# A change to a kernel

A Trainium2 kernel in raw Bass for eight cores. Each change is traced through the code before it is run; then its result is given, and at the end why.

## The inputs

The reference program's inputs, by name, type and shape, before any split over the cores:

~~~text
x: float32 [8, 128, 256]
ctx_2048: float32 [8, 128, 256]
mask_BxS2_bk0: bool [8, 128]
L0_xattn_W_qkv: float32 [768, 256]
L0_xattn_W_o: float32 [256, 256]
L0_xattn_beta_q: float32 []
L0_xattn_beta_k: float32 []
L0_xattn_gate: float32 []
L0_xattn_log_tau: float32 []
L0_ffn_gate_w: float32 [256, 8]
L0_ffn_w1: float32 [8, 256, 128]
L0_ffn_b1: float32 [8, 128]
L0_ffn_w2: float32 [8, 128, 256]
L0_ffn_b2: float32 [8, 256]
L0_ffn_shared_w1: float32 [256, 256]
L0_ffn_shared_b1: float32 [256]
L0_ffn_shared_w2: float32 [256, 256]
L0_ffn_shared_b2: float32 [256]
L1_xattn_Wq: float32 [256, 256]
L1_xattn_Wk: float32 [256, 256]
L1_xattn_Wv: float32 [256, 256]
L1_ffn_gate_w: float32 [8, 256]
L1_ffn_w1: float32 [8, 256, 176]
L1_ffn_w3: float32 [8, 256, 176]
L1_ffn_w2: float32 [8, 176, 256]
L1_ffn_sw1: float32 [256, 352]
L1_ffn_sw3: float32 [256, 352]
L1_ffn_sw2: float32 [352, 256]
L2_ffn_router_w: float32 [64, 256]
L2_ffn_gate_up_proj: float32 [64, 128, 256]
L2_ffn_down_proj: float32 [64, 256, 64]
L2_ffn_shared_gate_w: float32 [64, 256]
L2_ffn_shared_up_w: float32 [64, 256]
L2_ffn_shared_down_w: float32 [256, 64]
L2_ffn_shared_expert_gate_w: float32 [1, 256]
L3_xattn_Wh: float32 [2, 128, 128]
L3_xattn_wg_w: float32 [256, 256]
L3_xattn_wo_w: float32 [256, 256]
L3_xattn_gn_gamma: float32 [256]
L3_xattn_gn_beta: float32 [256]
L3_ffn_w_gate: float32 [256, 8]
L3_ffn_w_gate_up: float32 [8, 256, 256]
L3_ffn_w_down: float32 [8, 128, 256]
L3_ffn_w_sh_gate_up: float32 [256, 1024]
L3_ffn_w_sh_down: float32 [512, 256]
~~~

## The kernel

This version passes the check below. Parts that the changes do not touch are left out, as marked.

~~~python
from contextlib import ExitStack
import concourse.bass as bass
from concourse import mybir
F32 = mybir.dt.float32
F32R = mybir.dt.float32r
U8 = mybir.dt.uint8
ALU = mybir.AluOpType
ACT = mybir.ActivationFunctionType
AX = mybir.AxisListType
P = 128
D = 256
K = D // P
CORES = 8
B = 8
SQ = P // B
T = B * P
LN_EPS = 1e-5
RMS_EPS = 1e-6
GN_EPS = 1e-3
HEADS1 = 32
HD1 = D // HEADS1
G4 = 4 * HD1
GROUPS1 = D // G4
PAIR = 2 * SQ
STEP = 3 * SQ
HALF = HEADS1 // K
ROWS = P // 2
QUART = HALF // 2
TASKS = [(0, 1, True), (1, 1, True), (2, 1, True), (4, 1, False), (3, 1, True), (5, 1, False), (6, 2, False)]
# ... lines 30 to 36 stand in the diff
NEG = -3.0e38
class Ffn:
    def __init__(self, experts, unit, shared, gate_rows, top, up, act, widths, shared_last=False):
        self.experts, self.gate_rows, self.top, self.up, self.act = experts, gate_rows, top, up, act
        rows = [(unit, e) for e in range(experts)]
        rows = rows + [(shared, experts)] if shared_last else [(shared, None)] + rows
        edges = [sum(u for u, _ in rows[:i]) for i in range(len(rows) + 1)]
        self.groups, at = [], 0
        for width in widths:
            cut = [(max(a, at), min(b, at + width), e) for a, b, (_, e) in zip(edges, edges[1:], rows)]
            self.groups.append(Group(up, at, width, [(a - at, b - a, e) for a, b, e in cut if b > a]))
            at += width
        assert at == edges[-1]
class Group:
    def __init__(self, up, first, width, segments):
        self.up, self.first, self.width, self.segments = up, first, width, segments
        self.chunks = [(a, min(P, width - a)) for a in range(0, width, P)]
        self.down_at = up * K * width
        self.down_cols = len(self.chunks) * D
        self.cols = self.down_at + self.down_cols
FFN = [
    Ffn(8, 128, 256, 8, 2, 1, ACT.Gelu, [256, 512, 384, 128]),
    Ffn(8, 176, 352, 8, 2, 2, ACT.Silu, [352, 512, 512, 256, 128]),
    Ffn(64, 64, 64, 65, 8, 2, ACT.Silu, [512] * 7 + [384, 192], shared_last=True),
    Ffn(8, 128, 512, 8, 2, 2, ACT.Silu, [512, 512, 384, 128]),
]
GROUPS = [g for f in FFN for g in f.groups]
BASE = [sum(len(f.groups) for f in FFN[:n]) for n in range(len(FFN) + 1)]
MAXW = 512
DOWNW = max(g.down_cols for g in GROUPS)
SPLIT0 = BASE[1]
POOL_SPLIT = [BASE[1], BASE[1] + 1, BASE[1] + 2]
# ... lines 69 to 77 stand in the diff
_at = WHT_AT + K * P
for _f in FFN:
    GATE_AT.append(_at)
    _at += K * _f.gate_rows
REST_W = _at
F0_HIDDEN = sum(g.width for g in FFN[0].groups)
EARLY = 2 * K * D + 2 * K * D + F0_HIDDEN + 5 * B * HEADS1
RING, HIGHS = 12800, 8192
EARLY_AT = RING - EARLY
KF_AT = HIGHS - K * T - B * D
def places(sizes, room):
    spans, at = [], 0
    for n in sizes:
        at = 0 if at + n > room else at
        spans.append((at, at + n))
        at += n
    over = [max([j for j in range(i) if spans[j][0] < b and spans[j][1] > a], default=None) for i, (a, b) in enumerate(spans)]
    return spans, over
RING_SPANS, RING_OVER = places([g.down_at for g in GROUPS], RING)
HIGH_SPANS, HIGH_OVER = places([g.down_at for g in GROUPS[SPLIT0:]], HIGHS)
LATER_LOADS = sorted([(RING_OVER[g], 0, g) for g in range(11, len(GROUPS))] + [(g - DOWN_SLOTS + 2, 1, g) for g in range(8, len(GROUPS))])
SPLIT_BLOCKS = [2 * n + 1 for n in range(1, len(FFN))]
def program(nc, x_in, ident_in, coef_in, attn0_in, ctx_t, ctx_n, kv_in, rest_in, mask_in, b1_in, b2_in,
            gamma_in, beta_in, decay_in, headmask_in, w_in, out):
    with ExitStack() as ctx:
        def sb(name, shape, dt=F32):
            return ctx.enter_context(nc.sbuf_tensor(name, shape, dt))
        def sem(name):
# ... lines 106 to 120 left out
        kv_w = sb_early("kv_w", [P, K, 2 * D])
        kss, k_a, k_b, k_h, k_y = (sb_early(n, [P, B * HEADS1]) for n in ("kss", "k_a", "k_b", "k_h", "k_y"))
# ... lines 123 to 128 left out
        kf = turned_keys.enter_context(nc.sbuf_tensor("kf", [P, B, D], F32))
# ... lines 130 to 134 left out
        cn = sb("cn", [P, B, D + 1])
# ... lines 136 to 151 left out
        qd = sb("qd", [P, K, B * STEP])
        ed = sb("ed", [P, B * STEP])
# ... lines 154 to 156 left out
        with nc.sbuf_tensor("ksq", [P, B, D], F32) as ksq:
            pass
        v3 = sb("v3", [P, B, D])
# ... lines 160 to 162 left out
        vo = sb("vo", [P, B, GROUPS1, 2 * G4])
        qsq, qn = sb("qsq", [P, D]), sb("qn", [P, D])
        qss, q_y, q_a, q_b, q_h = (sb(n, [P, HEADS1]) for n in ("qss", "q_y", "q_a", "q_b", "q_h"))
        minus_means, wo_means = sb("minus_means", [P, B]), sb("wo_means", [P, K])
# ... lines 167 to 177 left out
        qx = phase1.enter_context(nc.sbuf_tensor("qx", [P, K, B // 2, QUART, 2 * SQ], F32))
# ... lines 179 to 187 left out
        ps = ctx.enter_context(nc.psum_tensor("ps", [P, 8, 512], F32))
# ... lines 189 to 208 left out
        v3_ps, v3_ready, diag_zero = sem("v3_ps"), sem("v3_ready"), sem("diag_zero")
# ... lines 210 to 214 left out
        kv_ps, kf_ready, vo_ready, ksq_ready = sem("kv_ps"), sem("kf_ready"), sem("vo_ready"), sem("ksq_ready")
        kt_ps, kt_ready = sem("kt_ps"), sem("kt_ready")
        vals_ps, sk_ready, mixed_out = sem("vals_ps"), sem("sk_ready"), [sem("mixed_out0"), sem("mixed_out1")]
# ... lines 218 to 247 left out
        def halves_of(g):
            n = GROUPS[g].down_at
            return (0, n // 2), (n // 2, n)
        def loaded(g):
            return up_loaded[g % UP_SEMS], 16 * (g // UP_SEMS + 1)
        def lows(g):
            return len([i for i in range(SPLIT0, g + 1) if i not in POOL_SPLIT])
        def pool_lows(g):
            return len([i for i in range(SPLIT0, g + 1) if i in POOL_SPLIT])
        def row_spans(group):
            full = sum(P for _, size in group.chunks if size == P)
            spans = [(group.width - full, slice(full, full + P))] if full < group.width else []
            return spans + ([(P, slice(0, full))] if full else [])
        def xt_count(block):
            return block + 1 if block < 4 else block
        def keys(b):
            return slice(b * P, (b + 1) * P)
        def batches(j):
            b, n, _ = TASKS[j]
            return slice(b, b + n)
        def tasks_for(first, end):
            return max(j for j, (b, n, _) in enumerate(TASKS) if b < end and b + n > first) + 1
        def with_values(j):
            return len([t for t in TASKS[:j + 1] if t[2]])
        def own(windows):
            if len(windows.shape) == 3:
                return windows.rearrange("p k (b t) -> p k b t", t=STEP)[:, :, :, 0:SQ]
            return windows.rearrange("p (b t) -> p b t", t=STEP)[:, :, 0:SQ]
# ... lines 276 to 281 stand in the diff
        def mixed(c, r):
            return (rr[:, c, r, :, :].rearrange("p h (b t) -> p h b t", t=SQ),
                    ps[:, 4 + 2 * c + r, :].rearrange("p (b h t) -> p h b t", b=B, h=4))
        LAST_UNIT = len(UNITS) - 1
        def unit_heads(u):
            return [slice(0, QUART), slice(QUART, HALF)] if u == LAST_UNIT else [slice(0, HALF)]
        def score_banks(u):
            return 2 * (u % 2)
        def mixes(c, r):
            return 4 * c + 4 + (r if c == K - 1 else 0)
        B1_BANKS = [(0, slice(1024, F0_HIDDEN)), (1, slice(0, 512)), (4, slice(512, 1024))]
        GATE_BANK, UP_BANK, HT_BANK, Y_BANK, X_BANK = 0, 2, 4, 6, 7
# ... lines 294 to 300 stand in the diff
            sp.dma_start(x[:, :], x_in).then_inc(ld_x, 16)
            sp.dma_start(ident[:, :], ident_in).then_inc(ld_ident, 16)
            sp.dma_start(attn0_w[:, 0, :, :].rearrange("p k d -> p (k d)"), attn0_in[:, 0:K * D]).then_inc(ld_a0, 16)
            for k in range(K):
                sp.dma_start(ct[:, k, :], ctx_t[k * P:(k + 1) * P, :]).then_inc(ld_ct[k], 16)
            for k in range(K):
                sp.dma_start(kv_w[:, k, :], kv_in[:, k * 2 * D:(k + 1) * 2 * D]).then_inc(ld_kv[k], 16)
            sp.dma_start(cn[:, :, 0:D], ctx_n.rearrange("b p d -> p b d")).then_inc(ld_cn, 16)
            sp.dma_start(attn0_w[:, 1, :, :].rearrange("p k d -> p (k d)"), attn0_in[:, K * D:2 * K * D]).then_inc(ld_wo, 16)
            sp.dma_start(rest_w[:, GATE_AT[0]:], rest_in[:, GATE_AT[0]:]).then_inc(ld_gates, 16)
            KV_AT = EARLY_AT + 2 * K * D + F0_HIDDEN
            def load_up(g):
                n, (a, b) = GROUPS[g].down_at, RING_SPANS[g]
                if RING_OVER[g] is not None:
                    sp.wait_ge(up_ps, RING_OVER[g] + 1)
                if b > EARLY_AT:
                    sp.wait_ge(y_ps, 1)
                if b > EARLY_AT + 2 * K * D:
                    sp.wait_ge(z_ready, SPLIT0)
                if b > KV_AT:
                    sp.wait_ge(vals_ps, 2)
                if b > KV_AT + 2 * K * D:
                    sp.wait_ge(sk_ready, 2 * len(UNITS) if b > RING - B * HEADS1 else 1)
                sp.dma_start(weights(g, 0, n), w_in[g][:, 0:n]).then_inc(loaded(g)[0], 16)
            def load_down(g):
                a, n, last = GROUPS[g].down_at, GROUPS[g].down_cols, g - DOWN_SLOTS
                if last >= 0:
                    sp.wait_ge(dn_ps, last + 1)
# ... lines 329 to 364 left out
        def _(pool):
# ... lines 366 to 377 left out
            pool.memset(vo[:, :, :, G4:2 * G4], 1.0).then_inc(const_ready, 1)
# ... lines 379 to 389 left out
            pool.wait_ge(kt_ps, B // 2)
# ... lines 391 to 399 left out
        def _(pe):
            def stay_busy(steps, bank=X_BANK):
                for _ in range(steps):
                    pe.matmul(ps[:, bank, 0:P], spare[:, :], spare[:, :], start=True, stop=True)
            def turn(block):
                stay_busy(WARM_TURN[block], bank=UP_BANK + 1 if block == 2 else X_BANK)
# ... lines 406 to 413 left out
                stay_busy(WARM_TURNED[block], bank=HT_BANK + 1 if block == 3 else UP_BANK + 1)
# ... lines 415 to 417 left out
            def project(dst, w, source):
                for k in range(K):
                    last = pe.matmul(dst, source(k), w(k), start=k == 0, stop=k == K - 1)
                return last
            def own_products(dst, weights, moving, steps, ready=()):
                for k in range(steps):
# ... lines 424 to 426 left out
                    for i in range(2):
                        for b in range(i, B, 2):
# ... lines 429 to 431 left out
            def own_keys(bank, ready=()):
                return own_products(lambda rows: ps[rows, bank, 0:P], lambda k, c: qd[:, k, c],
                                    lambda k, b: ct[:, k, keys(b)], K, ready)
            def own_context(bank, width):
                return own_products(lambda rows: ps[rows, bank, 0:width], lambda _, c: ed[:, c], lambda _, b: cn[:, b, 0:width], 1)
            def residual(block):
                if block:
                    pe.wait_ge(x_added, block)
                else:
                    pe.wait_ge(ld_x, 16)
                pe.matmul(ps[:, Y_BANK, 0:D], ident[:, :], x[:, :], start=True, stop=False)
            def centred_residual(block, width):
                pe.wait_ge(xn_ready, 2 * block + 2)
                pe.matmul(ps[:, Y_BANK, 0:width], ident[:, :], xn[:, 0:width], start=True, stop=False)
            def keys_values(j, steps=range(K)):
                b, n, values = TASKS[j]
                if j == 0:
                    pe.wait_ge(b1_ready, 1)
                if j == 1:
                    pe.wait_ge(b1_ready, 3)
                if TASK_BANKS[j] in TASK_BANKS[:j]:
                    before = max(i for i in range(j) if TASK_BANKS[i] == TASK_BANKS[j])
                    pe.wait_ge(vo_ready, with_values(before))
                width = 2 * D if values else D
                for i in range(n):
                    for k in steps:
                        if j == 0:
                            pe.wait_ge(ld_kv[k], 16)
                        last = pe.matmul(ps[:, TASK_BANKS[j], i * D:i * D + width], ct[:, k, keys(b + i)], kv_w[:, k, 0:width],
                                         start=k == 0, stop=k == K - 1)
                if K - 1 in steps:
                    last.then_inc(kv_ps, 1)
            def key_turns(w):
# ... lines 465 to 475 stand in the diff
                pe.wait_ge(ones_ready, 1)
                for halves, row in ((b1_hi, b1_h), (b1_lo, b1_l)):
                    for i, (bank, c) in enumerate(B1_BANKS):
                        pe.wait_ge(halves, i + 1)
                        last = pe.matmul(ps[:, bank, 0:c.stop - c.start], ones_r[:, :], row[:, c], start=row is b1_h, stop=row is b1_l)
                        if row is b1_l:
                            last.then_inc(b1_ps, 1)
            def attend0():
                pe.wait_ge(spare_ready, 1)
                stay_busy(WARM_START)
                pe.wait_ge(ld_ident, 16)
                turn(0)
                bias_rows()
                pe.wait_ge(ld_a0, 16)
                for e in range(K):
                    for k in range(K):
                        last = pe.matmul(ps[:, Q_BANKS[e], 0:P], attn0_w[:, 0, k, e * P:(e + 1) * P], tokens(0, k),
                                         start=k == 0, stop=k == K - 1)
                    last.then_inc(q_ps[e], 1)
                pe.wait_ge(ld_ct[0], 16)
                pe.wait_ge(qd_ready[0], 1)
                own_keys(3, ready=[(ld_ct[1], 16), (qd_ready[1], 1)]).then_inc(sc_ps, 1)
                for j in SORT_TASKS:
                    keys_values(j)
                pe.wait_ge(ep_ready, 1)
                pe.transpose(ps[:, 5, 0:P], ep[:, :], ident[:, :]).then_inc(ept_ps, 1)
                keys_values(GAP_TASK, steps=[0])
# ... lines 503 to 516 left out
            def up(g):
# ... lines 518 to 520 left out
                if g < SPLIT0:
                    pe.wait_ge(*loaded(g))
                    project(ps[:, UP_BANK + g % 2, 0:group.width],
# ... lines 524 to 528 left out
                    pe.wait_ge(wup_rest, pool_lows(g))
                else:
                    pe.wait_ge(wup_lo, lows(g))
                parts = [(k, xt_h, half) for k in range(K) for half in (highs, low_halves)] + [(k, xt_l, highs) for k in range(K)]
                for m in range(2):
                    dst = ps[:, (GATE_BANK, UP_BANK)[m] + g % 2, 0:group.width]
                    for p, (k, src, half) in enumerate(parts):
                        if g in BASE and m == 0 and src is xt_l:
                            pe.wait_ge(xl_ready, BASE.index(g))
                        a = (m * K + k) * group.width
                        last = pe.matmul(dst, src[:, k, :], half(g, a, a + group.width), start=p == 0, stop=p == len(parts) - 1)
                last.then_inc(up_ps, 1)
            def hidden_turn(g):
                pe.wait_ge(h_ready, g + 1)
                if g >= 2:
                    pe.wait_ge(ht_ready, g - 1)
                for a, size in GROUPS[g].chunks:
                    last = pe.transpose(ps[0:size, HT_BANK + g % 2, a:a + P], hid[:, g % 2, a:a + size], ident[:, :])
                last.then_inc(ht_ps, 1)
            def down(g, first, last_group):
                group, slot = GROUPS[g], g % DOWN_SLOTS
                pe.wait_ge(ht_ready, g + 1)
                pe.wait_ge(down_loaded[slot], 16 * (g // DOWN_SLOTS + 1))
                for c, (a, size) in enumerate(group.chunks):
                    last = pe.matmul(ps[:, Y_BANK, 0:D], ht[0:size, g % 2, a:a + P], down_ring[0:size, slot, c * D:(c + 1) * D],
                                     start=first and c == 0, stop=last_group and c == len(group.chunks) - 1)
                last.then_inc(dn_ps, 1)
            def experts(n):
# ... lines 557 to 563 stand in the diff
                turn(2 * n + 1)
                if n == 2:
                    centred_residual(5, D)
                if n == 0:
                    pe.wait_ge(ld_gates, 16)
                project(ps[:, HT_BANK + 1, 0:f.gate_rows], lambda k: router(n, k), lambda k: tokens(2 * n + 1, k)).then_inc(lg_ps, 1)
                if n:
                    pe.wait_ge(xh_ready, n)
                for i in range(count + 2):
                    if n == 1 and i == 1:
                        pe.wait_ge(v3_ready, 2)
                    if i < count:
                        up(g0 + i)
                    if 1 <= i <= count:
                        hidden_turn(g0 + i - 1)
                    if n == 0 and i < len(TASKS_AFTER):
                        for j in TASKS_AFTER[i]:
                            keys_values(j)
                    if n == 0 and i == 0:
                        pe.wait_ge(gate_ready, 1)
                        pe.transpose(ps[0:f.experts + 1, X_BANK, 0:P], gates[:, 0:f.experts + 1], ident[:, :]).then_inc(gt_ps, 1)
                    if n == 0 and i == 1:
                        pe.wait_ge(ld_b2, 16)
                        pe.wait_ge(gt_ready, 1)
                        pe.matmul(ps[:, Y_BANK, 0:D], gt[:, :], b2[:, :], start=False, stop=False)
                    if n == 0 and i < len(TURNS_AFTER):
                        for w in TURNS_AFTER[i]:
                            key_turns(w)
                    if i >= 2:
                        down(g0 + i - 2, n == 3 and i == 2, i == count + 1)
            def values3(b):
                for h in range(2):
                    at_ = (b % 2) * D + h * P
                    last = pe.matmul(ps[:, V3_BANKS[b // 2], at_:at_ + P], ct[:, h, keys(b)],
                                     rest_w[:, WH_AT + h * P:WH_AT + (h + 1) * P], start=True, stop=True)
# ... lines 599 to 605 stand in the diff
                def values(b):
                    last = project(ps[:, 4 + (b - B // 2) // 2, b % 2 * D:(b % 2 + 1) * D], lambda k: kv_w[:, k, D:2 * D],
                                   lambda k: ct[:, k, keys(b)])
                    if b % 2:
                        last.then_inc(vals_ps, 1)
                for b in range(B // 2, B - 1):
                    values(b)
                stay_busy(WARM_QUERIES)
                pe.wait_ge(qn_ready, 1)
# ... lines 615 to 626 stand in the diff
                            rows = slice(r * ROWS, (r + 1) * ROWS)
                            last = pe.matmul(ps[:, score_banks(u) + r, t * QUART * SQ:(t + 1) * QUART * SQ], kt[rows, c, keys(2 * w + t)],
                                             qx[rows, c, w, :, t * SQ:(t + 1) * SQ], start=True, stop=True)
# ... lines 630 to 637 stand in the diff
                        if r < len(unit_heads(u)):
                            pe.wait_ge(e1_ready, u + r + 1)
                        for t in range(2):
                            b = 2 * w + t
                            for s in range(2):
                                a = t * HALF * SQ + (2 * r + s) * 4 * SQ
                                last = pe.matmul(ps[2 * G4 * s:2 * G4 * (s + 1), 4 + 2 * c + r, b * 4 * SQ:(b + 1) * 4 * SQ],
                                                 vo[:, b, 4 * c + 2 * r + s, :], e1[:, u % 4, a:a + 4 * SQ],
                                                 start=True, stop=True)
                        if r + 1 == 2 or u == LAST_UNIT:
                            last.then_inc(o1_ps, 1)
                def output_turn(c, r):
                    pe.wait_ge(mixed_out[r], c + 1)
                    for h in range(4):
                        last = pe.transpose(ps[:, 4 + 2 * c + r, h * P:(h + 1) * P], rr[:, c, r, h, :], ident[:, :])
                    last.then_inc(rrt_ps, 1)
# ... lines 654 to 663 stand in the diff
                for b in range(4):
                    values3(b)
            def attend2():
                pe.wait_ge(ld_gb, 32)
                pe.matmul(ps[:, 0, :], spare[0:1, :], gb_row[:, :], start=True, stop=True).then_inc(gb_ps, 1)
                turn(4)
                pe.wait_ge(qd_ready[0], 2)
                own_keys(4, ready=[(qd_ready[1], 2)]).then_inc(sc_ps, 1)
                for b in (4, 5):
# ... lines 673 to 680 stand in the diff
            def retain():
                for h in range(2):
# ... lines 683 to 689 stand in the diff
                pe.matmul(ps[:, 1, 0:D], xt[:, 0, :], rest(1, 0), start=True, stop=False)
                for h in range(2):
                    pe.wait_ge(qd_ready[h], 3)
                    own_products(lambda rows: ps[rows, HEAD_BANKS[h], 0:P], lambda _, c: qd[:, h, c],
                                 lambda _, b: ct[:, h, keys(b)], 1).then_inc(a_ps, 1)
                pe.matmul(ps[:, 1, 0:D], xt[:, 1, :], rest(1, 1), start=False, stop=True).then_inc(wg_ps, 1)
                for h in range(2):
                    if h == 0:
                        pe.wait_ge(ld_headmask, 16)
                    pe.wait_ge(a_ready, h + 1)
                    last = pe.matmul(ps[:, 3, h * SQ:(h + 1) * SQ], a_own[:, h * P:(h + 1) * P], headmask[:, HALF:HALF + SQ],
                                     start=True, stop=True)
                last.then_inc(at_ps, 1)
                pe.wait_ge(offset_ready, 2)
                centred_residual(6, D + 1)
                pe.wait_ge(ad_ready, 1)
                pe.wait_ge(v3_ready, 4)
                for h in range(2):
                    cols = slice(h * P, (h + 1) * P)
                    last = own_products(lambda rows: ps[rows, 4, cols], lambda _, c: qd[:, h, c], lambda _, b: v3[:, b, cols], 1)
                last.then_inc(o3_ps, 1)
                pe.wait_ge(wgb_ready, 1)
                for k in range(K):
                    last = pe.transpose(ps[:, 0, k * P:(k + 1) * P], wbet[:, k * P:(k + 1) * P], ident[:, :])
                last.then_inc(wbt_ps, 1)
                stay_busy(WARM_GROUP_NORM)
                pe.wait_ge(wo_ready, 1)
                pe.wait_ge(wbt_ready, 1)
                for k in range(K):
                    last = pe.matmul(ps[:, Y_BANK, 0:D + 1], wbet_t[:, k, :], wo_c[:, k, :], start=False, stop=k == K - 1)
                last.then_inc(shift_ps, 1)
                for k in range(K):
                    pe.wait_ge(y3_ready, k + 1)
                    pe.transpose(ps[:, TURN_BANKS[k], 0:P], yn[:, k * P:(k + 1) * P], ident[:, :]).then_inc(y3t_ps, 1)
                for k in range(K):
                    pe.wait_ge(y3t_ready[k], 1)
                    last = pe.matmul(ps[:, OUT_BANK, 0:D + 1], qt[:, k, :], wo_c[:, k, :], start=k == 0, stop=k == K - 1)
                last.then_inc(y_ps, 1)
            attend0()
            experts(0)
            attend1()
            experts(1)
            attend2()
            experts(2)
            retain()
            experts(3)
        @block_.scalar
        def _(act):
            def copy(dst, src):
                return act.activation(dst, src, ACT.Copy)
            def keys_values(j):
                b, n, values = TASKS[j]
                act.wait_ge(kv_ps, j + 1)
                copy(kf[:, batches(j), :].rearrange("p b d -> p (b d)"), ps[:, TASK_BANKS[j], 0:n * D]).then_inc(kf_ready, 1)
                if j == 0:
                    act.wait_ge(const_ready, 3)
                if values:
                    copy(vo[:, b, :, 0:G4], ps[:, TASK_BANKS[j], D:2 * D].rearrange("p (g e) -> p g e", e=G4)).then_inc(vo_ready, 1)
# ... lines 748 to 754 stand in the diff
            def x_copy(block):
                act.wait_ge(xn_ready, 2 * (block + 1))
                copy(x[:, :], ps[:, Y_BANK, 0:D]).then_inc(x_added, 1)
            def table(function):
                act.activation(unused[:, :], rms_eps[:, :], function)
            def centre(rows):
                act.wait_ge(av_ps, 1)
                act.wait_ge(means_ready, 1)
                for b in range(rows.start, rows.stop):
                    act.activation(cn[:, b, 0:D], cn[:, b, 0:D], ACT.Identity, bias=minus_means[:, b:b + 1]).then_inc(centred, 1)
            def weights_out(n):
                act.wait_ge(ept_ps, n)
                if n == 1:
                    act.wait_ge(diag_zero, 2)
                copy(own(ed[:, :]), ps[:, 5, 0:P].rearrange("p (b t) -> p b t", t=SQ)).then_inc(ed_ready, 1)
            def high_up(g, parts=(0, 1)):
                act.wait_ge(*loaded(g))
                if HIGH_OVER[g - SPLIT0] is not None:
                    act.wait_ge(up_ps, SPLIT0 + HIGH_OVER[g - SPLIT0] + 1)
                elif HIGH_SPANS[g - SPLIT0][1] > KF_AT:
                    act.wait_ge(kt_ps, B // 2)
                    act.wait_ge(ksq_ready, len(TASKS))
                for a, b in [halves_of(g)[p] for p in parts]:
                    copy(highs(g, a, b), weights(g, a, b)).then_inc(wup_hi, 1)
            def values3(w):
                act.wait_ge(v3_ps, w + 1)
                copy(v3[:, 2 * w:2 * w + 2, :], ps[:, V3_BANKS[w], :].rearrange("p (b d) -> p b d", b=2)).then_inc(v3_ready, 1)
            def experts(n):
# ... lines 783 to 786 left out
                if n == 1:
                    values3(0)
                    values3(1)
# ... lines 790 to 796 left out
                for i in range(count + 1):
# ... lines 798 to 813 left out
                    if n == 0 and i == 1:
                        centre(slice(CENTRED_FIRST, B))
                    if n == 0 and i == 0:
                        act.wait_ge(gt_ps, 1)
                        copy(gt[:, :], ps[0:f.experts + 1, X_BANK, 0:P]).then_inc(gt_ready, 1)
# ... lines 819 to 821 left out
                    if n == 0 and i < len(TURNS_AFTER):
                        for w in TURNS_AFTER[i]:
                            key_copy(w)
# ... lines 825 to 840 left out
            act.dma_start(b1_row[:, :], b1_in.rearrange("(o c) -> o c", o=1)).then_inc(ld_b1, 16)
            act.dma_start(cvec[:, :], coef_in.rearrange("(o c) -> o c", o=1).broadcast_to([P, 4])).then_inc(ld_coef, 16)
            act.wait_ge(ld_b1, 16)
            for _, c in B1_BANKS:
                copy(b1_h[:, c], b1_row[:, c]).then_inc(b1_hi, 1)
            for i, (bank, c) in enumerate(B1_BANKS):
                act.wait_ge(b1_ps, i + 1)
                copy(b1[:, c], ps[:, bank, 0:c.stop - c.start]).then_inc(b1_ready, 1)
            act.wait_ge(ld_coef, 16)
            act.activation(cwork[:, 0:1], cvec[:, 2:3], ACT.Exp, scale=-1.0)
            act.activation(cwork[:, 1:2], cvec[:, 3:4], ACT.Exp).then_inc(coef_exp, 1)
            act.wait_ge(negm_ready, 1)
            act.activation(ex[:, :], sc[:, :], ACT.Exp, bias=negm[:, :]).then_inc(ex_ready, 1)
            act.wait_ge(const_ready, 2)
            table(ACT.Gelu)
            for j in SORT_TASKS[:-1]:
                keys_values(j)
            weights_out(1)
            keys_values(SORT_TASKS[-1])
            act.wait_ge(avt_ps, 1)
            copy(avt[:, 0, :], ps[:, AV_BANKS[0], 0:P]).then_inc(av_ready[0], 1)
            centre(slice(0, CENTRED_FIRST))
            x_copy(1)
            keys_values(GAP_TASK)
            keys_values(END_TASK)
            experts(0)
            def values(i):
                b = B // 2 + 2 * i
                act.wait_ge(vals_ps, i + 1)
                copy(vo[:, b:b + 2, :, 0:G4].rearrange("p b g e -> p (b g) e"),
                     ps[:, 4 + i, :].rearrange("p (g e) -> p g e", e=G4)).then_inc(vo_ready, 1)
            first_groups(1)
            x_copy(2)
            act.wait_ge(q1_ps, 1)
            act.wait_ge(rstd_ready, 3)
# ... lines 876 to 895 stand in the diff
            act.wait_ge(gb_ps, 1)
            copy(gb[:, :], ps[:, 0, :]).then_inc(gb_ready, 1)
            table(ACT.Exp)
            act.wait_ge(negm_ready, 2)
# ... lines 900 to 909 stand in the diff
                act.activation(a_own[:, h * P:(h + 1) * P], ps[:, HEAD_BANKS[h], 0:P], ACT.Copy, scale=rstd[:, :]).then_inc(a_ready, 1)
            act.wait_ge(wg_ps, 1)
            act.activation(wr[:, :], ps[:, 1, 0:D], ACT.Relu, scale=rstd[:, :]).then_inc(wr_ready, 1)
            act.wait_ge(wbt_ps, 1)
            copy(wbet_t[:, :, :].rearrange("p k t -> p (k t)"), ps[:, 0, 0:D]).then_inc(wbt_ready, 1)
            act.wait_ge(y3t_ps, 1)
            copy(qt[:, 0, :], ps[:, TURN_BANKS[0], 0:P]).then_inc(y3t_ready[0], 1)
            act.wait_ge(shift_ps, 1)
            copy(shifted[:, :], ps[:, Y_BANK, 0:D + 1]).then_inc(shift_ready, 1)
            experts(3)
        @block_.vector
        def _(dve):
            steps = [0]
            def step(instruction):
                instruction.then_inc(dve_step, 1)
                steps[0] += 1
                return steps[0]
            def after(instruction):
                dve.wait_ge(dve_step, step(instruction))
            def moments(src):
                after(dve.bn_stats(stat[:, 0:6], src))
                after(dve.bn_aggr(mv[:, :], stat[:, 0:6]))
            def norm(block):
                done = {1: (y_ps, 1), 2: (dn_ps, BASE[1]), 4: (dn_ps, BASE[2]), 6: (dn_ps, BASE[3])}
                src = x[:, :]
                if block in done:
                    dve.wait_ge(*done[block])
                    src = ps[:, Y_BANK, 0:D]
                elif block:
# ... lines 939 to 1035 left out
            def hidden(n, g):
# ... lines 1037 to 1042 left out
                if group.up == 2 and len(group.segments) > 1 and all(n_ == size for _, n_, _ in group.segments):
# ... lines 1044 to 1046 left out
                    v = ps[:, UP_BANK + g % 2, 0:group.width]
# ... lines 1048 to 1053 left out
                for a, size, e in group.segments:
                    u = slice(a, a + size)
                    h, s, v = hid[:, g % 2, u], s_act[:, g % 2, u], ps[:, UP_BANK + g % 2, u]
                    if group.up == 1 and e is None:
                        last = dve.tensor_copy(h, s)
                    elif group.up == 1:
                        last = dve.tensor_scalar(h, s, gates[:, e:e + 1], None, ALU.mult)
                    elif e is None:
# ... lines 1062 to 1072 left out
            def experts(n):
# ... lines 1074 to 1092 left out
                if n == 0:
                    dve.wait_ge(b1_ready, 3)
                    at_ = 0
                    for i in range(count + 1):
                        if i:
                            hidden(n, g0 + i - 1)
                        if i < count:
# ... lines 1100 to 1103 left out
                            dve.scalar_tensor_tensor(zb[:, g % 2, 0:w], ps[:, UP_BANK + g % 2, 0:w], rstd[:, :], b1[:, at_:at_ + w],
# ... lines 1105 to 1129 left out
            def attend1():
# ... lines 1131 to 1165 left out
                                          norms[:, :, heads].unsqueeze(3).broadcast_to([P, 2, QUART, SQ]),
                                          ALU.mult).then_inc(sk_ready, 1)
                def mixed_copy(c, r):
                    dve.wait_ge(o1_ps, mixes(c, r))
                    dve.tensor_copy(*mixed(c, r)).then_inc(mixed_out[r], 1)
                ahead = 3
                for u in range(ahead):
                    queries(u)
                for u in range(len(UNITS)):
                    scaled(u)
                    if u + ahead < len(UNITS):
                        queries(u + ahead)
                    if u == len(UNITS) - 3:
                        mixed_copy(0, 1)
                dve.wait_ge(x_added, 2)
                def attended(c):
                    dve.wait_ge(rrt_ps, 2 * c + 2)
                    def heads(r, s):
                        parts = ps[:, 4 + 2 * c + r, s * G4:]
                        return bass.AP(tensor=parts.tensor, offset=parts.offset,
                                       ap=[list(parts.ap[0]), [2 * G4, 2], [P + HD1, 4], [1, HD1]])
                    def recips(r):
                        return r1[:, 16 * c + 8 * r:16 * c + 8 * r + 8].rearrange("p (g h) -> p g h", h=4)
                    own_cols = slice(c * P, (c + 1) * P)
                    for r in range(2):
                        last = step(dve.reciprocal(recips(r), heads(r, 1)[:, :, :, 0]))
                    dve.wait_ge(dve_step, last)
                    for r in range(2):
# ... lines 1194 to 1199 stand in the diff
                dve.bn_stats(stat[:, 0:6], x[:, 0:P])
                attended(1).then_inc(x_added, 1)
            def attend2():
                norm(4)
                dve.tensor_copy(offset, mv[:, 0:1]).then_inc(offset_ready, 1)
                diagonal(TOKEN_BANKS, xt_ps, 5)
                dve.wait_ge(rstd_ready, 5)
                after(dve.tensor_scalar(rstd_s[:, :], rstd[:, :], D ** -0.5, None, ALU.mult))
                dve.wait_ge(sc_ps, 2)
                after(dve.scalar_tensor_tensor(sc[:, :], ps[:, 4, 0:P], rstd_s[:, :], maskb[:, :], ALU.mult, ALU.add))
                dve.tensor_reduce(negm[:, :], sc[:, :], AX.X, ALU.max, negate=True).then_inc(negm_ready, 1)
                low_up(BASE[2] + 2, parts=[1])
                dve.wait_ge(ex_ready, 2)
                after(dve.tensor_reduce(esum[:, :], ex[:, :], AX.X, ALU.add))
                after(dve.reciprocal(rsum[:, :], esum[:, :]))
                after(dve.tensor_scalar(rsum[:, :], rsum[:, :], valid[:, :], None, ALU.mult))
                dve.wait_ge(y_ps, 2)
                for c in (slice(0, P), slice(P, D + 1)):
                    dve.scalar_tensor_tensor(xn[:, c], ps[:, Y_BANK, c], rsum[:, :], xn[:, c], ALU.mult, ALU.add).then_inc(xn_ready, 1)
            def retain():
                norm(6)
                dve.tensor_tensor(offset, offset, mv[:, 0:1], ALU.add).then_inc(offset_ready, 1)
                turned(6)
                diagonal(Z_BANKS, z3_ps, 1)
                after(dve.tensor_reduce(wo_means[:, :], w_out, AX.X, ALU.add))
                after(dve.tensor_scalar(wo_c[:, :, D], wo_means[:, :], 1.0 / D, None, ALU.mult))
                dve.tensor_tensor(wo_c[:, :, 0:D], w_out, wo_c[:, :, D].unsqueeze(2).broadcast_to([P, K, D]), ALU.subtract).then_inc(wo_ready, 1)
                dve.wait_ge(at_ps, 1)
# ... lines 1228 to 1230 left out
                dve.tensor_scalar(own(qd[:, :, :]), at[:, :].rearrange("p (h s) -> p h s", h=2).unsqueeze(2).broadcast_to([P, 2, B, SQ]),
# ... lines 1232 to 1278 left out
def kernel(**inputs):
# ... lines 1280 to 1334 left out
    return cat([r.results[c]["y_out"].reshape(B, SQ, D) for c in range(CORES)], axis=1)
~~~

## The check

Each version is built for the chip and then run in the instruction-level simulator with its race detector on. The run must end, and the outputs must be finite and agree with the reference within bounds. A version can fail by a data race, a semaphore race, a deadlock, NaN or inf, wrong values, a read of memory that it has not written, or a refusal by the build. The simulator fills memory that was never written with NaN and refuses most reads of bytes that still belong to an earlier tile.

## Change 1, to the kernel above

~~~diff
--- before.py
+++ after.py
@@ -30,7 +30,8 @@
 TASK_BANKS = [0, 1, 0, 4, 1, 0, 1]
 SORT_TASKS, GAP_TASK, END_TASK = [0, 1, 2], 3, 4
 TASKS_AFTER = [[5], [6]]
-TURNS_AFTER = [[], [0], [1], [2], [3]]
+TURNS_AFTER = [[], [0], [1]]
+LATE_TURNS, LATE_TURN_BANKS = [2, 3], {2: 0, 3: 1}
 CENTRED_FIRST = 5
 SUMS_AFTER = {0: (0, 3), 2: (3, 6), 3: (6, 8)}
 CLIP = 54
@@ -69,9 +70,9 @@
 UP_SEMS, DOWN_SLOTS = 8, 4
 WARM_START = 6
 WARM_SUM = [0, 0]
-WARM_TURN = [0, 0, 5, 0, 1, 1, 3, 1]
-WARM_TURNED = [1, 1, 1, 1, 1, 0, 1, 1]
-WARM_QUERIES, WARM_GROUP_NORM = 1, 2
+WARM_TURN = [0, 0, 2, 0, 1, 1, 0, 1]
+WARM_TURNED = [1, 1, 1, 1, 1, 0, 0, 1]
+WARM_QUERIES, WARM_WEIGHTS, WARM_GROUP_NORM = 1, 2, 2
 WH_AT = 3 * K * D
 WHT_AT = WH_AT + K * P
 GATE_AT = []
@@ -276,6 +277,8 @@
         def window(b):
             a = b * STEP - b % 2 * SQ
             return slice(a, a + PAIR)
+        def turned_keys_bank(w):
+            return LATE_TURN_BANKS.get(w, X_BANK)
         def pair(b):
             return slice(b // 2 * PAIR, (b // 2 + 1) * PAIR)
         UNITS = [(c, w) for c in range(K) for w in range(B // 2)]
@@ -294,7 +297,7 @@
         Q_BANKS, AV_BANKS, Z_BANKS = [2, 5], [5, 3], [0, 3]
         TOKEN_BANKS = [UP_BANK, X_BANK]
         HEAD_BANKS, TURN_BANKS, OUT_BANK = [2, 5], [5, 3], 1
-        V3_BANKS = [1, 3, 1, 3]
+        V3_BANKS = [1, 3, 1, 4]
         block_ = ctx.enter_context(nc.Block())
         @block_.sync
         def _(sp):
@@ -465,11 +468,11 @@
                 pe.wait_ge(kf_ready, tasks_for(2 * w, 2 * w + 2))
                 if w == 0:
                     pe.wait_ge(gt_ready, 1)
-                else:
+                elif w not in LATE_TURNS:
                     pe.wait_ge(kt_ready, w)
                 for k in range(K):
                     for t in range(2):
-                        last = pe.transpose(ps[:, X_BANK, (2 * k + t) * P:(2 * k + t + 1) * P],
+                        last = pe.transpose(ps[:, turned_keys_bank(w), (2 * k + t) * P:(2 * k + t + 1) * P],
                                             kf[:, 2 * w + t, k * P:(k + 1) * P], ident[:, :])
                 last.then_inc(kt_ps, 1)
             def bias_rows():
@@ -557,7 +560,7 @@
                 f, count, g0 = FFN[n], len(FFN[n].groups), BASE[n]
                 if n == 2:
                     pe.wait_ge(gb_ready, 1)
-                    pe.wait_ge(v3_ready, 4)
+                    pe.wait_ge(v3_ready, 3)
                 if n < 2:
                     stay_busy(WARM_SUM[n], bank=GATE_BANK)
                     residual(2 * n + 1)
@@ -599,7 +602,8 @@
                 if b % 2:
                     last.then_inc(v3_ps, 1)
             def attend1():
-                pe.wait_ge(kt_ready, B // 2)
+                for w in LATE_TURNS:
+                    key_turns(w)
                 turn(2)
                 pe.wait_ge(ld_rest, 16)
                 project(ps[:, 2, 0:D], lambda k: rest(0, k), lambda k: tokens(2, k)).then_inc(q1_ps, 1)
@@ -615,12 +619,13 @@
                 for k in range(K):
                     last = pe.transpose(ps[:, Y_BANK, k * P:(k + 1) * P], qn[:, k * P:(k + 1) * P], ident[:, :])
                 last.then_inc(qnt_ps, 1)
-                values(B - 1)
                 def scores(u):
                     c, w = UNITS[u]
                     pe.wait_ge(kt_ready, w + 1)
                     pe.wait_ge(qx_ready, u + 1)
-                    if u >= 2:
+                    if u < 2:
+                        pe.wait_ge(kt_ready, B // 2)
+                    else:
                         pe.wait_ge(sk_ready, 2 * (u - 1))
                     for t in range(2):
                         for r in range(2):
@@ -630,8 +635,7 @@
                     last.then_inc(s1_ps, 1)
                 def mix(u):
                     c, w = UNITS[u]
-                    if u == 0:
-                        pe.wait_ge(vo_ready, B // 2 + 2)
+                    pe.wait_ge(vo_ready, B // 2 + max(0, w - 1))
                     if u == len(UNITS) // 2:
                         pe.wait_ge(qx_ready, len(UNITS))
                     for r in range(2):
@@ -654,10 +658,13 @@
                 for u in range(len(UNITS) + 2):
                     if u < len(UNITS):
                         scores(u)
-                    if u > LAST_UNIT:
-                        output_turn(0, u - LAST_UNIT - 1)
+                    if u == 1:
+                        values(B - 1)
                     if u >= 2:
                         mix(u - 2)
+                    if u == LAST_UNIT + 1:
+                        for r in range(2):
+                            output_turn(0, r)
                 for r in range(2):
                     output_turn(1, r)
                 pe.wait_ge(sk_ready, 2 * LAST_UNIT + 2)
@@ -673,8 +680,7 @@
                     values3(b)
                 pe.wait_ge(ex_ready, 2)
                 pe.transpose(ps[:, 5, 0:P], ex[:, :], ident[:, :]).then_inc(ept_ps, 1)
-                for b in (6, 7):
-                    values3(b)
+                stay_busy(WARM_WEIGHTS)
                 pe.wait_ge(ed_ready, 2)
                 pe.wait_ge(centred, B)
                 own_context(Y_BANK, D + 1).then_inc(y_ps, 1)
@@ -683,7 +689,9 @@
                     wt = rest_w[:, WHT_AT + h * P:WHT_AT + (h + 1) * P]
                     last = pe.matmul(ps[:, 5, h * P:(h + 1) * P], wt, wt, start=True, stop=True)
                 last.then_inc(g3_ps, 1)
+                values3(6)
                 turn(6)
+                values3(7)
                 pe.wait_ge(g3_ready, 1)
                 for h in range(2):
                     pe.matmul(ps[:, Z_BANKS[h], 0:P], g3[:, h, :], tokens(6, h), start=True, stop=True).then_inc(z3_ps[h], 1)
@@ -748,7 +756,7 @@
             def key_copy(w):
                 act.wait_ge(kt_ps, w + 1)
                 copy(kt[:, :, 2 * w * P:2 * (w + 1) * P],
-                     ps[:, X_BANK, :].rearrange("p (k t) -> p k t", k=K)).then_inc(kt_ready, 1)
+                     ps[:, turned_keys_bank(w), :].rearrange("p (k t) -> p k t", k=K)).then_inc(kt_ready, 1)
             def mixed_copy(c, r):
                 act.wait_ge(o1_ps, mixes(c, r))
                 copy(*mixed(c, r)).then_inc(mixed_out[r], 1)
@@ -876,20 +884,22 @@
             act.activation(qsq[:, :], ps[:, 2, 0:D], ACT.Square, scale=rstd[:, :]).then_inc(qsq_ready, 1)
             act.wait_ge(qss_ready, 1)
             act.activation(q_y[:, :], qss[:, :], ACT.Abs_reciprocal_sqrt, bias=rms_eps[:, :], scale=1.0 / HD1).then_inc(qrs_ready, 1)
+            for w in LATE_TURNS:
+                key_copy(w)
             values(0)
             table(ACT.Exp)
-            values(1)
             for u in range(len(UNITS)):
                 for i, heads in enumerate(unit_heads(u)):
                     act.wait_ge(sk_ready, 2 * u + (1 + i if u == LAST_UNIT else 2))
                     both = e1[:, u % 4, :].rearrange("p (b n) -> p b n", b=2)[:, :, heads.start * SQ:heads.stop * SQ]
                     act.activation(both, both, ACT.Exp, scale=HD1 ** -0.5).then_inc(e1_ready, 1)
+                if u == 0:
+                    values(1)
                 if u in (1, 3):
                     high_up(BASE[1] + 2, parts=[u // 2])
                 if u == len(UNITS) - 3:
                     mixed_copy(0, 0)
             mixed_copy(1, 0)
-            mixed_copy(1, 1)
             table(ACT.Silu)
             high_up(BASE[1] + 3)
             experts(1)
@@ -900,10 +910,10 @@
             act.activation(ex[:, :], sc[:, :], ACT.Exp, bias=negm[:, :]).then_inc(ex_ready, 1)
             weights_out(2)
             values3(2)
-            values3(3)
             experts(2)
             act.wait_ge(g3_ps, 1)
             copy(g3[:, :, :].rearrange("p h d -> p (h d)"), ps[:, 5, 0:D]).then_inc(g3_ready, 1)
+            values3(3)
             act.wait_ge(rstd_ready, 7)
             for h in range(2):
                 act.wait_ge(a_ps, h + 1)
@@ -1194,6 +1204,8 @@
                         cols = slice(c * P + r * ROWS, c * P + (r + 1) * ROWS)
                         last = step(dve.tensor_tensor(y1[:, cols].rearrange("p (g h d) -> p g h d", h=4, d=HD1), heads(r, 0),
                                                       recips(r).unsqueeze(3).broadcast_to([P, 2, 4, HD1]), ALU.mult))
+                    if c == 0:
+                        mixed_copy(1, 1)
                     dve.wait_ge(dve_step, last)
                     return dve.tensor_tensor(x[:, own_cols], x[:, own_cols], y1[:, own_cols], ALU.add)
                 after(attended(0))
~~~

### Trace

1. The hunks in order.
 - `TURNS_AFTER` ends at turn 1. `LATE_TURNS = [2, 3]` use banks 0 and 1.
 - Warm-up counts change, and `WARM_WEIGHTS` is new.
 - `turned_keys_bank(w)` is added.
 - `V3_BANKS[3]` goes from 3 to 4.
 - `key_turns` skips its `kt_ready` wait for late turns and writes the new bank.
 - `experts(2)` on PE waits `v3_ready` 3 instead of 4.
 - `attend1` on PE replaces `kt_ready >= 4` by the two late turns.
 - `values(B - 1)` moves to u == 1 of the unit loop. `scores` gains a `kt_ready` wait for u < 2. `mix` waits `vo_ready` per unit. Both `output_turn(0, r)` move to u == 9.
 - `values3(6)` and `values3(7)` move to `retain`, around `turn(6)`.
 - ACT: `key_copy` reads the new bank, late copies precede `values(0)`, `values(1)` follows unit 0's exponentials, `mixed_copy(1, 1)` leaves, and `values3(3)` moves after the g3 copy.
 - DVE: `attended(0)` calls `mixed_copy(1, 1)`.

2. Counts on `kt_ps` and `kt_ready`. PE runs turns 0 and 1 at i = 1 and 2 of `experts(0)`, then 2 and 3, so `kt_ps` still reaches 4. ACT runs `key_copy` 0 and 1 in `experts(0)` and 2, 3 later, each waiting `kt_ps >= w + 1`; `kt_ready` reaches 4. FFN[0] has four groups, so i reaches 5 on PE and the guarded ACT loop reaches 4; both visit indices 1 and 2. Counts agree.

3. Does another wait on `kt_ps >= 4` close a cycle? `high_up` waits `kt_ps >= B // 2` when its span passes `KF_AT` without an earlier occupant. `KF_AT` = 8192 - 2*1024 - 8*256 = 4096. Group 4 needs `down_at` = 2*2*352 = 1408, groups 5 and 6 need 2048 each, and group 7 needs 1024. Places run 0-1408, 1408-3456, 3456-5504 and 5504-6528. Thus group 6, `BASE[1] + 2`, is the first past 4096. The calls `high_up(BASE[1] + 2, parts=[u // 2])` sit in ACT's unit loop, after the late copies. ACT's `first_groups(1)` is left out; it precedes the late copies and presumably covers groups 4 and 5, whose spans stop at 3456. Neither takes the wait. Pool's `pool.wait_ge(kt_ps, B // 2)` needs only PE's turns, whose inputs `kf_ready` come from ACT before `experts(0)`. No cycle is shown.

4. Does ACT arrive at late copies without needing work behind them? Before them stand `x_copy(2)`, `q1_ps`, `qsq` and `q_y`. PE issues both late turns before `turn(2)` and `q1_ps`; those turns wait only for `kf_ready`, at most 7. PE then projects q1 into bank 2, calls `values(4..6)`, waits `qn_ready`, and transposes qn. `qn_ready` comes from DVE after `qrs_ready`, which ACT gives before `key_copy(2)`. Order closes.

5. Banks 0 and 1 at the late turns. In `experts(0)`, bank 0 is `GATE_BANK` and bank 1 held key tasks. `TASK_BANKS` = [0,1,0,4,1,0,1]: tasks 5 and 6 used banks 0 and 1. Are those read before the overwrite? Turn 2 waits `tasks_for(4, 6)`: TASKS with b < 6 and b + n > 4 are j = 3 (batch 4) and j = 5 (batch 5), giving `kf_ready >= 6`. Task 5 has values False, so ACT's kf copy is its only printed ACT reader and bank 0 is clear. Turn 3 waits task 6, `kf_ready >= 7`, clearing bank 1. Does DVE read task banks too, for key sums (`ksq_ready`)? kf is an SBUF copy, and `ksq_ready` work is left out; `high_up` waits it before overwriting the kf region, consistent with a read from kf. FFN[0] has up = 1, so it writes no gate product to bank 0. b1 reads were finished by `b1_ready`. Closed on the printed lines.

6. Banks 0 and 1 as score banks. `score_banks(0)` = 0, so scores(0) writes banks 0 and 1, which ACT still reads in `key_copy(2)` and `key_copy(3)`. The added `pe.wait_ge(kt_ready, B // 2)` for u < 2 makes PE wait both copies. scores(1) writes 2 and 3, qx is awaited; bank 2 held q1, read by ACT's Square and DVE before `qn_ready`. scores(2) waits `sk_ready >= 2`. Closed.

7. Bank 7, X_BANK, now free earlier. Turn 1 was copied by `key_copy(1)`. Who writes bank 7 next? `turn(2)` stays busy in `UP_BANK + 1`, bank 3, but its token transposes may land in bank 7; `mixed(1, 1)` is bank 4 + 2 + 1 = 7 also. The removed `pe.wait_ge(kt_ready, B // 2)` protected bank 7 from ACT's last copy. Does anything replace it for `key_copy(1)`? The new `key_turns(2)` takes no `kt_ready` wait. It does wait `kf_ready`, which is older. On ACT's queue `key_copy(1)` runs at i = 2 of `experts(0)`, followed by later work at i = 3, 4, then `x_copy(2)`, which increments `x_added`. `turn(2)` needs the normalised block 2, whose DVE `norm(2)` waits `dn_ps >= 4`; group 3's down needs `h_ready` 4, which DVE makes from ACT's activation of group 3 at i = 3. ACT is strict FIFO, and that activation comes after `key_copy(1)`, provided it is issued after it in the loop. Group 3's activation at i = 3 follows i = 2's `key_copy(1)`. The chain ACT copy, ACT Gelu, `h_ready`, PE `down(3)` covers program order; the writer is guarded by the later ACT result. Completion in strict FIFO order supports the bank being free.

8. Banks 4 and 5: `values(4), values(5)` fill bank 4 and values(6), values(7) bank 5 (`HT_BANK` = 4). Previously values(7) followed the qn transposes; now it is issued at u = 1 before mix(0) at u = 2. ACT's `values(0)` waits `vals_ps >= 1`, given by b = 5. `values(1)` waits 2, given by b = 7 after scores(1). ACT waits in between only for `sk_ready` 2 and exponentials of unit 0, needing scores(0). Scores(1) needs `qx_ready >= 2`, from DVE's queries, with three ahead. ACT at `values(1)` waits PE's u = 1, which does not need ACT beyond `kt_ready`. No cycle.

9. mix waits and banks. mix(0), c = 0, w = 0 writes banks 4 and 5 at columns b*64 for b = 0, 1. It waits `vo_ready >= 4 + max(0, w - 1)` = 4 for w = 0. The old wait was 6, covering ACT's `values(0)` and `values(1)` reads of banks 4 and 5. Does 4 leave a collision? mix(0) at r = 0 waits `e1_ready >= u + r + 1` = 1, and ACT's unit 0 exponential follows `values(0)` in FIFO, so bank 4 is free. At r = 1, `unit_heads(0)` has one entry, so no further wait. mix(0) r = 1 writes bank 5, while ACT `values(1)` reads bank 5 after the first exponential. Between: PE reaches mix(0) at u = 2, after scores(2), which waits `qx_ready >= 3` and `sk_ready >= 2`. `sk_ready` 2 is DVE scaling unit 0, before ACT's exponential 0. Neither depends on `values(1)`. So ordering of bank 5's ACT read against PE's write rests on `vo_ready >= 4`.

10. What values does `vo_ready` hold then? Tasks with values are j = 0, 1, 2, 4: four increments by `experts(0)`. `values(0)` makes 5, `values(1)` makes 6. For w = 0 and 1 the wait is 4, for w = 2 it is 5, for w = 3 it is 6. Thus mix(0) passes at 4. ACT's `values(1)` reads `ps[:, 5, :]` with all 512 columns on all partitions; mix(0) r = 1 writes `ps[0:64]` and `ps[64:128]` of bank 5, columns 0:128. These are among values(6)'s columns, so data are lost as well as the bank collided with.

11. Could another wait of PE cover it? scores(3) at u = 3 waits `sk_ready >= 4`, after mix(0). scores(2) waits `kt_ready` 3 and `qx_ready` 3; DVE ran `queries(0..2)` ahead, with no printed ACT dependence. The `e1_ready >= 1` increment belongs to the activation right before `values(1)`, so PE's release and ACT's read of bank 5 start together: r = 0 matmuls go first to bank 4 (four of them), then r = 1 to bank 5, while the ACT copy of 512 columns runs about 600 ns. The Trainium skill's PSUM page says a TensorE write and a ScalarE read in one bank and quadrant at once collide. Nothing orders the pair.

12. Remaining places. `output_turn(0, 1)` waits `mixed_out[1] >= 1`; counts keep DVE's `mixed_copy(0, 1)` then `mixed_copy(1, 1)`, and `o1_ps` mixes(1, 1) = 9 exists. `attended(0)` waits `rrt_ps >= 2`, supplied at u = 9. `output_turn(1, 1)` waits `mixed_out[1] >= 2`, issued by DVE before `attended(1)`. No cycle. For `v3_ready`, `retain` waits 4 and ACT's `values3(3)` follows g3; bank 4 is then written by `own_products` after `v3_ready >= 4`. Bank 4's prior hidden transposes are consumed before `dn_ps` feeds `norm(6)`, though `values3(6)` itself waits no such thing: the last use of bank 4 is group 16's or another even group's ht copy, awaited by `down` through `ht_ready` before `retain`. That closes.

13. The forecast is a race in bank 5: mix(0) r = 1 against ACT's `values(1)`, which the lowered `vo_ready` wait no longer orders. It occurs on the ordinary schedule. The late key turns, the `attended(0)` move and the v3 moves appear ordered.

Verdict before the run: it fails with a data race (chance of passing: 9 in 100).

### Result

The version failed with a data race.

~~~text
PsumBankConflict: PSUM bank conflict (core 0): PE WRITE(ps) and the earlier Activation READ(ps) both use PSUM bank 5, partitions 0-31, and nothing orders them: the earlier instruction is Activation instruction #59 and engine PE is only synchronized with Activation instructions through #58.
Prior Instruction I-1337 : ACT Activation wait:S[vals_ps]>=2 out=[dt.float32@vo_set+3072:[[4096, 128], [64, 16], [1, 32]]] in=[dt.float32@ps_set+2560:[[4096, 128], [1, 512]], 0, 1, 0] func=ActivationFunctionType.Copy  update:S[vo_ready]++1
Current Instruction I-456 :  PE Matmult out=[dt.float32@ps_set+2560:[[4096, 64], [1, 64]]] in=[dt.float32@e1_set+128:[[2048, 128], [1, 64]], dt.float32@vo_set+128:[[4096, 128], [1, 64]]] start_tensor_calc=True stop_tensor_calc=True tile_size=(128, 64) tile_position=(0, 0) 
~~~

## Trying a fix

Steps 9 to 11 found it. Activation #59 is ACT's `values(1)` reading bank 5 after `vals_ps` 2; PE I-456 is `mix(0)`'s r = 1 write. `e1_ready` reaches #58; the weakened `vo_ready` wait misses #59. Bank 5 needs count 6; bank 4 needs 5.

~~~diff
--- before.py
+++ after.py
@@ -636,8 +636,9 @@
                 def mix(u):
                     c, w = UNITS[u]
-                    pe.wait_ge(vo_ready, B // 2 + max(0, w - 1))
                     if u == len(UNITS) // 2:
                         pe.wait_ge(qx_ready, len(UNITS))
                     for r in range(2):
+                        if u == 0:
+                            pe.wait_ge(vo_ready, B // 2 + 1 + r)
                         if r < len(unit_heads(u)):
                             pe.wait_ge(e1_ready, u + r + 1)
~~~

Unit 0 now waits for `vo_ready` 5 before bank 4 and 6 before bank 5, which also covers all later reads of `vo`. ACT's `values(1)` needs `vals_ps` 2, issued at u == 1 before `mix(0)`, and unit 0's exponential ahead of it needs `sk_ready` 2, which `scores(0)` leads to, so no cycle forms. The main risk is a hidden second fault: the late key turns, bank 7 after `key_copy(1)`, or the moved `values3` calls, whose ordering rests partly on left-out lines. Chance of passing: 83 in 100.

The patched version passed the check.

The run confirms that the wait orders ACT's read of bank 5 before `mix(0)` writes the bank, in the simulator (the patched version was not run on a chip). The patch cures the fault. Unit 0's bank 4 products may still go ahead of `values(1)`, while its bank 5 products give up that overlap. The explicit 5 for bank 4 repeats an order that `e1_ready` already gives. No printed line shows another place to mend.

## Why change 1 failed

The rule is that a bank's next writer on another engine has to be ordered after its last reader, here by a wait for a count that includes that reader. The Trainium skill's PSUM page asks for this by bank and quadrant. Before the change, `mix(0)` waited for `vo_ready` 6, both value copies included, and ACT made both copies ahead of unit 0's exponential.

A chip could be harmed: by the same page, a TensorE write and a ScalarE read in one bank and quadrant at once collide, and the hardware does not arbitrate (not run).

The trace in hindsight. The forecast was right, and by the real cause. Steps 9 to 11 decided it. The counts 4, 4, 5, 6 over w, the columns 0:128 and the time of about 600 ns (186 + 0.833 * 512 = 612) recount correctly.

Steps 1 and 12 are false in "move to u == 9" and "supplied at u = 9": there are 8 units and `LAST_UNIT` is 7, so the turns run at u = 8. Nothing hangs on it. Step 3 is also false where it says that the turns' `kf_ready` inputs come from ACT "before `experts(0)`". PE issues tasks 5 and 6 inside `experts(0)` (`TASKS_AFTER`), so ACT's copies of them, which turns 2 and 3 await as 6 and 7, come later. The race does not depend on this.

Step 3 guessed with "presumably covers groups 4 and 5", and step 7 rested on an unprinted loop order. The failing run reports only the bank 5 pair; the late turns, the `attended(0)` move and the `values3` moves are supported by the patched version, which keeps them and passed.

To carry over. When a copy out of a PSUM bank is moved later on its engine and a counted wait is lowered, check that the new count, or another wait ahead of the bank's next writer, includes that very copy or something ordered after it. A wait that is met by the instruction just ahead of the copy does not.
